# A change to a kernel

A Trainium2 kernel in raw Bass. Each change is traced through the code before it is run; then its result is given, and at the end why.

## The inputs

From the reference program:

~~~python
kernel_name = 'mk_adj_preln_d4_adj_r2_cad9c5'
~~~

The reference program's inputs, by name, type and shape:

~~~text
x: float32 [16, 512, 128]
adj: float32 [512, 512]
L0_gnn_W1: float32 [128, 128]
L0_gnn_b1: float32 [128]
L0_gnn_W2: float32 [128, 128]
L0_gnn_b2: float32 [128]
L1_gnn_Wg0: float32 [128, 128]
L1_gnn_bg0: float32 [128]
L1_gnn_Wg1: float32 [128, 128]
L1_gnn_bg1: float32 [128]
L1_gnn_Wih: float32 [4, 512, 128]
L1_gnn_Whh: float32 [4, 512, 128]
L1_gnn_bih: float32 [4, 512]
L1_gnn_bhh: float32 [4, 512]
L2_gnn_W1: float32 [256, 128]
L2_gnn_b1: float32 [256]
L2_gnn_g1: float32 [256]
L2_gnn_be1: float32 [256]
L2_gnn_W2: float32 [128, 256]
L2_gnn_b2: float32 [128]
L2_gnn_g2: float32 [128]
L2_gnn_be2: float32 [128]
L3_gnn_Wqkv: float32 [128, 384]
L3_gnn_Wo: float32 [128, 128]
~~~

## The kernel

This version passes the check below. Parts that the changes do not touch are left out, as marked.

~~~python
from contextlib import ExitStack, contextmanager
import concourse.bass as bass
from concourse import mybir
F32=mybir.dt.float32
ALU=mybir.AluOpType
ACT=mybir.ActivationFunctionType
AX=mybir.AxisListType
P=128
N=512
NT=N//P
class Steps:
    def __init__(self, sem, base=0):
        self.sem, self.base, self.n = sem, base, 0
    def inc(self, ins):
        self.n += 1
        ins.then_inc(self.sem, 1)
    def at(self):
        return self.base + self.n
def column(ap3, i):
    return ap3[:, :, bass.ds(i, 1)].rearrange("p t o -> p (t o)")
def constants(nc, sem, ident, ones, below, sub):
    filled=sem("filled"); shaped=sem("shaped")
    with nc.Block() as block:
        @block.gpsimd
        def _(pool):
# ... lines 26 to 29 left out
            nc.gpsimd.affine_select(out=below[:],in_=below[:],compare_op=ALU.is_gt,fill=0.0,base=-1,pattern=[[P,NT],[-1,N]],channel_multiplier=1).then_inc(shaped,1)
            nc.gpsimd.affine_select(out=sub[:],in_=sub[:],compare_op=ALU.is_equal,fill=0.0,base=-1,pattern=[[P,NT],[-1,N]],channel_multiplier=1).then_inc(shaped,1)
            pool.wait_ge(shaped,3)
def laplacian(nc, sem, psum, ident, adj_dram, adj, adjT, deg, L):
    with ExitStack() as c:
        sb1=lambda n,s: c.enter_context(nc.sbuf_tensor(n,s,F32))
# ... lines 36 to 38 left out
        with nc.Block() as block:
# ... lines 40 to 55 left out
            def _(act):
                for t in range(NT):
                    act.wait_ge(tr,t+1)
                    nc.scalar.copy(adjT[:,t,:],psum[t][:]).then_inc(copied,1)
                act.wait_ge(step,5+NT)
                nc.scalar.activation(st[:,4,:],st[:,3,:],ACT.Sqrt).then_inc(rt,1)
            @block.vector
            def _(v):
                k=Steps(step)
                def link(ins):
                    k.inc(ins); v.wait_ge(step,k.at())
                v.wait_ge(loaded,16)
                nc.vector.tensor_reduce(st[:,0,:],adj[:],AX.X,ALU.add).then_inc(step,1); k.n+=1
# ... lines 69 to 74 left out
                link(nc.vector.tensor_tensor(st[:,3,:],st[:,8,:],st[:,2,:],ALU.subtract))
# ... lines 76 to 79 left out
                link(nc.vector.reciprocal(st[:,5,:],st[:,4,:]))
# ... lines 81 to 83 left out
                link(nc.vector.reciprocal(st[:,6,:],st[:,5,:]))
# ... lines 85 to 92 left out
                    for b in (tmp,tmp2):
                        k.inc(nc.vector.scalar_tensor_tensor(out=b[:,t,t*P:(t+1)*P],in0=ident[:],scalar=st[:,3,t:t+1],in1=b[:,t,t*P:(t+1)*P],op0=ALU.mult,op1=ALU.add))
                v.wait_ge(bc,1)
                link(nc.vector.tensor_copy(row[:],psum[4][:]))
                for t in range(NT):
                    k.inc(nc.vector.scalar_tensor_tensor(out=L[:,t,:],in0=tmp[:,t,:],scalar=st[:,7,t:t+1],in1=row[:],op0=ALU.mult,op1=ALU.mult))
                    k.inc(nc.vector.tensor_tensor(LT[:,t,:],tmp2[:,t,:],row[:],ALU.mult))
                v.wait_ge(step,k.at())
                for t in range(NT):
                    link(nc.vector.scalar_tensor_tensor(out=L[:,t,:],in0=LT[:,t,:],scalar=st[:,7,t:t+1],in1=L[:,t,:],op0=ALU.mult,op1=ALU.add))
                for t in range(NT):
                    link(nc.vector.tensor_scalar(L[:,t,:],L[:,t,:],0.5,None,ALU.mult))
                for t in range(NT):
                    link(nc.vector.tensor_tensor(L[:,t,t*P:(t+1)*P],L[:,t,t*P:(t+1)*P],ident[:],ALU.subtract))
DIS=6+NT+8
PANEL=8
# ... lines 109 to 115 stand in the diff
    return v
def slot(m):
    return PANEL-1-m%PANEL if m//PANEL%2==0 else PANEL+m%PANEL
def pending(m):
    s=[slot(q) for q in range(max(1,PANEL*version(m)),m)]
# ... lines 121 to 150 stand in the diff
                pe.wait_ge(x_ready,1)
                for t in range(NT):
                    nc.tensor.matmul(MA[t][:],ident[:],A0[:,t,:],start=True,stop=True).then_inc(master,1)
                def transposed(p):
                    lo=G_+PANEL*(p%2)
                    for t in range(panel_block(p),NT):
                        ins=nc.tensor.transpose(GT[0:SPREAD+PANEL,t*P:(t+1)*P],XG[:,t,lo:lo+SPREAD+PANEL],ident[:])
                    ins.then_inc(gt_ps,1)
                def updated(p, t):
                    c0=PANEL*p
# ... lines 161 to 219 stand in the diff
                updated(p,NT-1)
                for t in range(NT):
                    pe.wait_ge(squares,t+1)
                    ins=nc.tensor.matmul(XR[:],ones[:],dsub[:,t,:],start=t==0,stop=t==NT-1)
                ins.then_inc(rest_ps,1)
            @block.scalar
            def _(act):
                def rows_copied(p):
                    c0=panel_block(p)*P
                    act.wait_ge(gt_ps,p+1)
                    nc.scalar.copy(gta[:,c0:N],GT[0:SPREAD+PANEL,c0:N]).then_inc(gt_copied,1)
                    for dst,src in ((0,SPREAD),(SPREAD,0)):
                        nc.scalar.activation(gtb[dst:dst+PANEL,c0:N],GT[src:src+PANEL,c0:N],ACT.Copy,scale=-1.0).then_inc(gt_copied,1)
                def tile_copied(p, t):
# ... lines 234 to 262 stand in the diff
            @block.vector
            def _(v):
# ... lines 265 to 388 stand in the diff
                for t in range(NT):
                    link(nc.vector.tensor_tensor(dsub[:,t],below[:,t],V[:,t],ALU.mult))
                    nc.vector.tensor_tensor(dsub[:,t],dsub[:,t],dsub[:,t],ALU.mult).then_inc(squares,1)
                v.wait_ge(rest_ps,1)
                link(nc.vector.tensor_scalar(rest,XR[:],0.0,None,ALU.is_gt))
                link(nc.vector.tensor_tensor(tau[:],tau[:],rest,ALU.mult))
                link(nc.vector.tensor_scalar(rest,rest,2.0,-1.0,ALU.mult,ALU.add))
                link(nc.vector.tensor_tensor(esub[:],esub[:],rest,ALU.mult))
                link(nc.vector.tensor_tensor(esub[:,1:N],esub[:,1:N],rest[:,0:N-1],ALU.mult))
def diagonal_rows(nc, sem, psum, ident, A_cols, esub, d, e, neg_d, neg_e2, bound, k_index):
    with ExitStack() as c:
        sb1=lambda n,s: c.enter_context(nc.sbuf_tensor(n,s,F32))
        blk=sb1("diag_blk",[P,NT,P]); dc=sb1("d_col",[P,NT]); ab=sb1("abs_de",[P,2,N]); mx=sb1("max_de",[P,2]); ki=c.enter_context(nc.sbuf_tensor("k_int",[P,NT],mybir.dt.int32))
        step=sem("diag_step"); bc=sem("diag_bc"); io=sem("diag_iota")
        with nc.Block() as block:
# ... lines 404 to 407 left out
            def _(pe):
                pe.wait_ge(step,NT+1)
                for t in range(NT):
                    ins=nc.tensor.matmul(psum[0][:,t*P:(t+1)*P],dc[:,t:t+1].broadcast_to([P,P]),ident[:],start=True,stop=True)
                ins.then_inc(bc,1)
            @block.vector
            def _(v):
                k=Steps(step)
                def link(ins):
                    k.inc(ins); v.wait_ge(step,k.at())
# ... lines 418 to 420 left out
                link(nc.vector.tensor_reduce(dc[:],blk[:],AX.X,ALU.add))
# ... lines 422 to 439 left out
UNROLL=16
LEVELS=5
LANES=1+LEVELS
LEAF=N>>LEVELS
PIVOT=1e-30
E2_MIN=1e-36
def eigenvalues(nc, sem, psum, ident, neg_d, neg_e2, bound, k_index, lam):
    with ExitStack() as c:
        sb1=lambda n,s: c.enter_context(nc.sbuf_tensor(n,s,F32))
# ... lines 449 to 457 left out
        with nc.Block() as block:
# ... lines 459 to 485 left out
            def _(act):
                def sweep(s):
                    for h in range(HALVES):
                        act.wait_ge(ready,s*HALVES+(h+1))
                        if h>=2: act.wait_ge(counted,s*HALVES+(h-1))
                        nc.scalar.activation(flag[:,h%2],ring[:,h%2].rearrange("p a u k -> p (a u k)"),ACT.Sign,bias=pivot[:,0:1]).then_inc(flagged,1)
# ... lines 492 to 494 left out
            def _(v):
                k=Steps(step)
                def link(ins):
                    k.inc(ins); v.wait_ge(step,k.at())
                def counts(s):
                    k.inc(nc.vector.memset(rr[:],0.0)); v.wait_ge(step,k.at())
                    nc.vector.memset(points_mark[:],0.0).then_inc(points,1)
                    v.sem_clear(swp); r=Steps(swp)
                    at=[0,0]
                    for h in range(HALVES):
                        v.wait_ge(xd_ready,s*HALVES+(h+1))
                        for u in range(UNROLL):
                            for op in range(2):
                                for dr in range(2):
                                    a=h*UNROLL+u
                                    slot=u if dr==0 else UNROLL-1-u
                                    if at[dr]: v.wait_ge(swp,at[dr])
                                    R,S=rr[:,dr],ring[:,h%2,dr,slot,:]
# ... lines 513 to 518 left out
                                if h and u==0 and op==0: nc.vector.memset(mark[:],0.0).then_inc(ready,1)
                    v.wait_ge(swp,r.at())
                    nc.vector.memset(mark[:],0.0).then_inc(ready,1)
# ... lines 522 to 548 left out
                with v.Fori(1,SWEEPS+1) as s:
                    v.sem_clear(step); k.n=0
# ... lines 551 to 561 left out
                v.sem_clear(step); k.n=0
# ... lines 563 to 566 left out
def eigenvectors(nc, sem, psum, ident, d, e, lam, Z, Zt):
    with ExitStack() as c:
        sb1=lambda n,s: c.enter_context(nc.sbuf_tensor(n,s,F32))
        LW=LANES*NT
# ... lines 571 to 573 left out
        c2=c.enter_context(ExitStack()); sb1=lambda n,s: c2.enter_context(nc.sbuf_tensor(n,s,F32))
# ... lines 575 to 578 left out
        DEEP=4
        LD=[[psum[2*i+dr][:,0:LEAF*LW] for dr in range(2)] for i in range(DEEP)]
        with nc.Block() as block:
# ... lines 582 to 592 left out
            def _(v):
                k=Steps(step)
                def link(ins):
                    k.inc(ins); v.wait_ge(step,k.at())
# ... lines 597 to 606 left out
                for l in range(1,LANES):
                    h=N>>l; n=(1<<l)-1; m=h//LEAF
                    k.inc(nc.vector.memset(ek[:,h:N:h,l],0.0))
                    cut=ea[:,h:N:h].unsqueeze(2).broadcast_to([P,n,NT])
# ... lines 611 to 619 left out
                for j in range(NL):
                    leaf=(j,NL-1-j)
                    v.wait_ge(ld_ready,j+1)
                    for u in range(LEAF):
                        for op in range(4):
                            for dr in range(2):
# ... lines 626 to 635 left out
                                elif op==0:
                                    less=LD[j%DEEP][dr][:,q*LW:(q+1)*LW] if u<LEAF-1 else end.rearrange("p l g -> p (l g)")
# ... lines 638 to 649 left out
def vectors_from_factors(nc, sem, psum, ident, d, e, lam, fac, ek, Z, Zt):
    with ExitStack() as c:
        sb1=lambda n,s: c.enter_context(nc.sbuf_tensor(n,s,F32))
# ... lines 653 to 655 left out
        step=sem("vec2_step"); io=sem("vec2_iota"); bc=sem("lam_bc"); sq=sem("norm2_ready"); rt=sem("norm_root"); zt_ready=sem("zt_ready"); zp=sem("z_ps")
        sc=lambda j: s4[:,j,:]
        MN,MXP,NRM,Y,R,INV,ZL,RHO,VU,VAL,ACTV,REM,SGN,T0,T1=range(15)
        with nc.Block() as block:
# ... lines 660 to 681 left out
            def _(v):
                k=Steps(step)
                def link(ins):
                    k.inc(ins); v.wait_ge(step,k.at())
# ... lines 686 to 733 left out
                for l in range(1,LANES):
# ... lines 735 to 737 left out
                    below=lambda b: b[:,:,h-1:N:2*h]
# ... lines 739 to 768 left out
def back_transform(nc, sem, psum, ident, V, tau, U, UT):
    with ExitStack() as c:
        sb1=lambda n,s: c.enter_context(nc.sbuf_tensor(n,s,F32))
# ... lines 772 to 828 left out
                def link(ins):
                    k.inc(ins); v.wait_ge(dv,k.at())
# ... lines 831 to 865 left out
def symmetric_eigenvectors(nc, sem, psum, ident, ones, adj_dram, adj, adjT, deg, U, UT):
    with ExitStack() as c:
# ... lines 868 to 871 left out
        A=UT; V=sb("V",[P,NT,N]); tau=sb("tau",[P,N]); d=sb("d",[P,N]); e=sb("e",[P,N+1]); lam=sb("lam",[P,NT])
# ... lines 873 to 875 left out
        below=sb("below",[P,NT,N]); sub=sb("sub",[P,NT,N])
# ... lines 877 to 894 left out
def load_parameters(nc, sem, psum, ident, prm, w):
    with ExitStack() as c:
        sb1=lambda n,s: c.enter_context(nc.sbuf_tensor(n,s,F32))
        rows=sb1("param_rows",[NROWS,P]); lw=[sb1("wih_in",[P,16,P]),sb1("whh_in",[P,16,P])]; w1=sb1("l2w1_in",[P,2,P]); w2=sb1("l2w2_in",[P,2*P])
        ld=sem("param_loaded"); tp=sem("param_ps"); ev=sem("param_done")
        with nc.Block() as block:
            @block.sync
            def _(sp):
# ... lines 903 to 907 left out
                for name,(r,k) in ROWS.items():
                    src=prm[name]
                    src=src.rearrange("a (g j) -> (a g) j",j=P) if len(src.shape)==2 else src.rearrange("(g j) -> g j",j=P)
# ... lines 911 to 950 left out
ROWS={"L1_gnn_bih":(0,16),"L1_gnn_bhh":(16,16),"L0_gnn_b1":(32,1),"L2_gnn_b1":(33,2),"L2_gnn_g1":(35,2),"L2_gnn_be1":(37,2),"L2_gnn_b2":(39,1),"L2_gnn_g2":(40,1),"L2_gnn_be2":(41,1),"L1_gnn_bg0":(42,1)}
NROWS=43
NLOADS=NT+len(ROWS)+4+6+2
def layernorm_relu(nc, sem, tag, X, H):
    with ExitStack() as c:
        sb1=lambda n,s: c.enter_context(nc.sbuf_tensor(n+tag,s,F32))
        bs=sb1("ln_bn",[P,NT,B,6]); st=sb1("ln_stats",[P,8,NT,B])
        stats=sem("ln_stats"+tag); step=sem("ln_step"+tag); vr=sem("ln_var"+tag); rt=sem("ln_root"+tag); co=sem("ln_coef"+tag); ou=sem("ln_out"+tag); last=sem("ln_last"+tag)
        MEAN,DIF,VAR,Y,Q,RS,NB=range(7)
        ACT_T=NT-1
        with nc.Block() as block:
# ... lines 962 to 964 left out
                def link(ins):
                    k.inc(ins); v.wait_ge(step,k.at())
# ... lines 967 to 1000 left out
            def _(act):
                def root(t):
# ... lines 1003 to 1015 left out
def two_layers(nc, sem, tag, psum, H, M1, W1, b1, bias1, W2, b2row, M2, X=None, HT=None):
    with ExitStack() as c:
        sb1=lambda n,s: c.enter_context(nc.sbuf_tensor(n+tag,s,F32))
        hs=sb1("h_in",[P,2,NT,D]); ag=sb1("agg",[P,2,N]); hd=sb1("hid",[P,2,N]); hb=sb1("hid_raw",[P,2,N]); os=sb1("lin2",[P,NT,GROUP,D])
        names=("staged","agg_ps","agg_sb","hid_ps","hid_biased","hid_sb","out_ps","out_sb","y_ps","y_sb")
        S={n:sem(n+tag) for n in names}
        NG=B//GROUP
        AGG,HID,OUT,Y=psum[0:2],psum[2:4],psum[4:6],psum[6:8]
# ... lines 1024 to 1127 left out
        sb1=lambda n,s: c.enter_context(nc.sbuf_tensor(n+tag,s,F32))
        gt=sb1("gates",[P,2,4,cols]); C=sb1("cell2",[P,2,cols]); th=sb1("tanh_c",[P,2,cols]); h2=sb1("state2",[P,2,cols]); fa=sb1("forget",[P,2,cols]); ia=sb1("input",[P,2,cols])
        gates_ps=sem("gates_ps"+tag); gates_sb=sem("gates_sb"+tag); cell=sem("cell"+tag); tc=sem("tanh_c"+tag); st=sem("state"+tag); outd=sem("window_out"+tag); loc=sem("lstm_step"+tag)
        I,F_,G,O=range(4)
# ... lines 1132 to 1208 left out
def add_transposed(nc, sem, tag, psum, ident, HT, X, scale=None, bias=None):
    with ExitStack() as c:
        sb1=lambda n,s: c.enter_context(nc.sbuf_tensor(n+tag,s,F32))
        q=sb1("ht_in",[P,2,N])
        stg=sem("ht_staged"+tag); tp=sem("ht_ps"+tag); ad=sem("ht_added"+tag)
        with nc.Block() as block:
            @block.scalar
            def _(act):
                with act.Fori(0,B//2) as j:
                    for u in range(2):
                        act.wait_ge(tp,j*2)
                        src=HT[:,bass.ds(j*2+u,1),:].rearrange("p o n -> p (o n)")
# ... lines 1221 to 1240 left out
        sb1=lambda n,s: c.enter_context(nc.sbuf_tensor(n,s,F32))
# ... lines 1242 to 1260 left out
                def link(ins):
                    k.inc(ins); v.wait_ge(step,k.at())
# ... lines 1263 to 1283 left out
        sb1=lambda n,s: c.enter_context(nc.sbuf_tensor(n,s,F32))
# ... lines 1285 to 1298 left out
                    def link(ins):
                        k.inc(ins); v.wait_ge(step,k.at())
# ... lines 1301 to 1386 left out
        sb1=lambda n,s: c.enter_context(nc.sbuf_tensor(n,s,F32))
# ... lines 1388 to 1390 left out
        S={n:sem("att_"+n) for n in names}
# ... lines 1392 to 1397 left out
                nc.gpsimd.tensor_copy(am[:],adj[:]).then_inc(S["masked"],1)
# ... lines 1399 to 1518 left out
    def sem(name):
        made.append(nc.alloc_semaphore(name=name)); return made[-1]
# ... lines 1521 to 1527 left out
        psum=[c.enter_context(nc.psum_tensor(f"ps{i}",[P,512],F32)) for i in range(8)]
        ident=sb("ident",[P,P]); ones=sb("ones",[P,P]); deg=sb("deg",[P,NT])
# ... lines 1530 to 1532 left out
        w={"X":sb("x",[P,NT,B,D]),"WihT":sb("WihT",[P,16,P]),"WhhT":sb("WhhT",[P,16,P]),"cols":sb("param_cols",[P,NROWS]),"L2W1T":sb("L2W1T",[P,2*P]),"L2W2T":sb("L2W2T",[P,2*P]),"gate_bias":sb("gate_bias",[P,2,16]),
           "L0_gnn_b2":sb("l0b2_row",[P,D]),"L1_gnn_bg1":sb("bg1_row",[P,D])}
# ... lines 1535 to 1538 left out
        X=w["X"]; H=sb("h",[P,NT,B,D]); cols=w["cols"]
# ... lines 1540 to 1572 left out
~~~

## The check

Each version is built for the chip and then run in the instruction-level simulator with its race detector on. The run must end, and the outputs must be finite and agree with the reference within bounds. A version can fail by a data race, a semaphore race, a deadlock, NaN or inf, wrong values, a read of memory that it has not written, or a refusal by the build. The simulator fills memory that was never written with NaN and refuses most reads of bytes that still belong to an earlier tile. The race detector takes semaphore waits and drains, with what follows from them, as order. Queue order serves between TensorE's matmuls and transposes, except in the row-tile case below; on another engine it does not order a compute instruction's write after an earlier compute instruction's read, whatever the distance. It also counts as data races, when nothing orders them, two engines on one PSUM bank and 32-partition quadrant, reads included; two matmuls from different row tiles of one tiling mode into one bank and quadrant; and two Pool instructions in which different Q7 cores both read or both write the same 16 partitions, the cores being counted from each operand's start partition. A wait on an engine's compute instruction covers its earlier compute instructions. Most reads of SBUF or PSUM bytes last written under another tensor's name are refused, padding included.

## Change 1, to the kernel above

~~~diff
--- before.py
+++ after.py
@@ -109,7 +109,8 @@
 DELTA=1e-12
 TINY=1e-30
 def panel_block(p): return PANEL*p//P
-def panel_lag(p): return (5,4,2,2)[panel_block(p)]
+def panel_lag(p): return (5,4,4,3)[panel_block(p)]
+def update_from(p): return (1,1,2,2)[panel_block(p)]
 def version(m):
     v=0
     while PANEL*(v+1)+panel_lag(v)<=m: v+=1
@@ -121,30 +122,38 @@
     return (min(s),max(s)+1) if s else None
 def copies_of(v):
     return sum(NT-panel_block(p) for p in range(v))
+def update_tile(m):
+    p=m//PANEL-1
+    if p<0: return None
+    t=panel_block(p)+m%PANEL-update_from(p)
+    return (p,t) if m%PANEL>=update_from(p) and t<NT else None
+def products(m):
+    return sum(1 for q in range(1,m+1) if pe_tiles(q))
+def pe_tiles(m):
+    b=m//P
+    if b==NT-1: return range(NT-1,NT)
+    return range(b+1,NT) if b<2 and not update_tile(m) else range(0)
 def tridiagonalise(nc, sem, psum, ident, ones, below, sub, A0, A1_, V, tau, esub):
     with ExitStack() as c:
         sb1=lambda n,s: c.enter_context(nc.sbuf_tensor(n,s,F32))
-        SPREAD=32; E_,X_,Y_,C_,G_=range(5); CW=G_+2*SPREAD
-        XG=sb1("vectors",[P,NT,CW]); prod=sb1("pair_products",[P,NT,2,2*PANEL]); gp=sb1("pair_parts",[P,2,2*PANEL]); cprod=sb1("correction_products",[P,2,NT,4*PANEL]); cor=sb1("correction",[P,2,NT])
-        sq=sb1("small_products",[P,2,NT]); nrm=sb1("norm_part",[P,1]); dp=sb1("dot_part",[P,1]); px=sb1("A_x_col",[P,NT]); xym=sb1("x_y_below",[P,NT,2]); xt=sb1("x_scaled",[P,NT]); yq=sb1("y_scaled",[P,NT]); pc=sb1("p_col",[P,NT]); ubh=sb1("half_bu",[P,NT])
-        junk=sb1("products",[P,NT,N]); s=sb1("refl",[P,2,16]); tiny=sb1("tiny",[P,1]); dsub=sb1("delta_sub",[P,NT,N])
+        SPREAD=32; E_,X_,Y_,C_,PC_,G_=range(6); CW=G_+2*SPREAD; SLOTS=2*PANEL
+        XG=sb1("vectors",[P,NT,CW]); prod=sb1("pair_products",[P,NT,2,SLOTS]); gp=sb1("norm_and_pair_parts",[P,1+2*SLOTS]); cprod=sb1("correction_products",[P,2,NT,2*SLOTS]); cor=sb1("correction",[P,2,NT])
+        sq=sb1("small_products",[P,3,NT]); dp=sb1("dot_parts",[P,2]); px=sb1("A_x_col",[P,NT]); xym=sb1("x_y_below",[P,NT,2]); xt=sb1("x_scaled",[P,NT]); yq=sb1("y_scaled",[P,NT]); ubh=sb1("half_bu",[P,NT]); hs=sb1("sub_signed",[P,NT])
+        junk=sb1("products",[P,NT,N]); s=sb1("refl",[P,2,10]); tiny=sb1("tiny",[P,1]); dsub=sb1("delta_sub",[P,NT,N])
         gta=sb1("pairs_rows",[SPREAD+PANEL,N]); gtb=sb1("pairs_rows_neg",[SPREAD+PANEL,N])
-        x_ready=sem("x_ready"); nrm_ready=sem("norm_part_ready"); gp_ready=sem("pair_parts_ready"); u_ready=sem("u_and_beta_ready"); y_ready=sem("y_ready"); c_ready=sem("A_col_ready"); dp_ready=sem("dot_part_ready"); w_ready=sem("w_ready"); ds=sem("dve_step"); e_ready=sem("unit_col_ready")
-        xrow_ps=sem("xrow_ps"); s2_ps=sem("s2_ps"); sel_ps=sem("alpha_and_rows_ps"); g_ps=sem("pair_dots_ps"); Ax_ps=sem("Ax_ps"); at_ps=sem("y_at_pivot_ps"); dot_ps=sem("u_dot_y_ps"); master=sem("A_in_psum"); gt_ps=sem("pairs_rows_ps"); up_ps=sem("A_updated_ps"); rest_ps=sem("rest_ps")
-        root=sem("root"); s2_kept=sem("s2_kept"); ub_ready=sem("bu_ready"); ubh_ready=sem("half_bu_ready"); kept=sem("refl_kept"); gt_copied=sem("pairs_rows_copied"); A_copied=sem("A_copied"); squares=sem("rest_squares")
+        x_ready=sem("x_ready"); nrm_ready=sem("norm_part_ready"); gp_ready=sem("pair_parts_ready"); h_ready=sem("sign_ready"); u_ready=sem("beta_ready"); y_ready=sem("y_ready"); c_ready=sem("A_col_ready"); dp_ready=sem("dot_parts_ready"); kap_ready=sem("kappa_ready"); pc_ready=sem("p_col_ready"); w_ready=sem("w_ready"); ds=sem("dve_step"); e_ready=sem("unit_col_ready")
+        xrow_ps=sem("xrow_ps"); s2_ps=sem("s2_ps"); sel_ps=sem("rows_ps"); g_ps=sem("pair_dots_ps"); Ax_ps=sem("Ax_ps"); dot_ps=sem("u_dots_ps"); master=sem("A_in_psum"); gt_ps=sem("pairs_rows_ps"); up_ps=sem("A_updated_ps"); rest_ps=sem("rest_ps")
+        root=sem("root"); hs_ready=sem("sub_signed_ready"); ub_ready=sem("bu_ready"); ubh_ready=sem("half_bu_ready"); kept=sem("refl_kept"); gt_copied=sem("pairs_rows_copied"); A_copied=sem("A_copied"); squares=sem("rest_squares")
         MA=psum[0:4]; XR,GT=psum[4:6]
-        LAST=N-1; PANELS=N//PANEL; TAIL=(NT-1)*P
-        NORM=psum[6][:,0:CW]; ROWS=psum[7][:,0:CW]
-        FREE0=P+panel_lag(P//PANEL-1)
-        shares=lambda m: m<FREE0
-        def gdot(m): return psum[7][:,2*CW:3*CW] if shares(m) else psum[0][:,0:CW] if m<TAIL else psum[1][:,0:CW]
-        def ax(m): return psum[5][:,0:1]
-        def dot_at(m): return (psum[6][:,CW:CW+2],psum[7][:,CW:CW+2]) if m<TAIL else (psum[0][:,0:2],None)
+        LAST=N-1; PANELS=N//PANEL; TAIL=(NT-1)*P; SEP=2*P
+        NG=psum[6][:,0:1+2*SLOTS]; ROWS=psum[7][:,0:CW]
         by_kind=lambda a: a[:,G_:CW].rearrange("p (e s) -> p e s",s=SPREAD)
+        halves=lambda a: a[:,1:1+2*SLOTS].rearrange("p (e s) -> p e s",s=SLOTS)
+        def pair_dots(m): return halves(psum[6]) if m<SEP else halves(psum[0]) if m<TAIL else by_kind(psum[1])
+        def dots(m): return psum[6][:,2+2*SLOTS:4+2*SLOTS] if m<TAIL else psum[0][:,0:2]
+        def ax(m): return psum[5][:,0:1] if m<TAIL else psum[0][:,2:3]
         A=(A0,A1_)
-        Y,R,H,T2,K_,E1,KAP,A1,M_,N2_,S_,TQ,T0,Q,S2C=range(15)
-        on_pe={0:range(1,NT),1:range(2,NT),2:range(0),3:range(3,NT)}
-        ax_count=lambda m: sum(1 for q in range(1,m+1) if on_pe[q//P])
+        Y,R,H,T2,N2_,S_,T0,Q,KAP,KAPH=range(10)
         with nc.Block() as block:
             @block.tensor
             def _(pe):
@@ -161,59 +170,55 @@
                     pe.wait_ge(gt_copied,3*p+3)
                     pe.wait_ge(A_copied,copies_of(p))
                     nc.tensor.matmul(MA[t][:,c0:N],gta[:,t*P:(t+1)*P],gtb[:,c0:N],start=False,stop=True,skip_group_check=True).then_inc(up_ps,1)
-                def update_tiles(m):
-                    p=m//PANEL-1; j=m%PANEL
-                    if p<0 or j==0 or j>=panel_lag(p): return [],[]
-                    tiles=list(range(panel_block(p),NT))
-                    if panel_lag(p)==2: return [(p,t) for t in tiles[:1]],[(p,t) for t in tiles[1:]]
-                    return [(p,tiles[j-1])],[]
+                def pivot(m): return ident[:,m%P:m%P+1].broadcast_to([P,P])
+                def last_slot(m): return G_+SPREAD+pending(m)[1] if pending(m) else G_
                 for m in range(1,N):
-                    b=m//P; a=A[version(m)%2]; L=pending(m); hi=G_+SPREAD+L[1] if L else G_
-                    at=ident[:,m%P:m%P+1].broadcast_to([P,P])
-                    between,after=update_tiles(m)
-                    DOT,AT=dot_at(m)
-                    def pairs_known():
-                        if m>1: pe.wait_ge(w_ready,m-1); pe.wait_ge(ub_ready,m-1)
+                    b=m//P; a=A[version(m)%2]; L=pending(m); tiles=pe_tiles(m)
                     def product():
-                        if not on_pe[b]: return
+                        if not tiles: return
                         pe.wait_ge(A_copied,copies_of(version(m)))
-                        if m>PANEL: pe.wait_ge(gt_copied,3*((m-1)//PANEL))
-                        for t in on_pe[b]:
-                            ins=nc.tensor.matmul(ax(m),a[:,t,(NT-1)*P:N],XG[:,t,X_:X_+1],start=t==on_pe[b][0],stop=t==NT-1)
+                        if b<NT-1 and m>PANEL: pe.wait_ge(gt_copied,3*((m-1)//PANEL))
+                        for t in tiles:
+                            ins=nc.tensor.matmul(ax(m),a[:,t,TAIL:N],XG[:,t,X_:X_+1],start=t==tiles[0],stop=t==NT-1)
                         ins.then_inc(Ax_ps,1)
                     pe.wait_ge(x_ready,m)
                     if b<NT-1:
                         for t in range(b,NT):
                             ins=nc.tensor.transpose(XR[:,t*P:(t+1)*P],XG[:,t,X_:X_+1].broadcast_to([P,P]),ident[:])
                         ins.then_inc(xrow_ps,1)
-                        pe.wait_ge(nrm_ready,m); pairs_known()
-                        nc.tensor.matmul(NORM[:,0:1],ones[:],nrm[:],start=True,stop=True).then_inc(s2_ps,1)
-                        nc.tensor.matmul(ROWS[:,X_:hi],at,XG[:,b,X_:hi],start=True,stop=True).then_inc(sel_ps,1)
-                        if L:
+                        if m>=SEP:
+                            pe.wait_ge(nrm_ready,m); pe.wait_ge(kap_ready,m-1)
+                            nc.tensor.matmul(NG[:,0:1],ones[:],gp[:,0:1],start=True,stop=True).then_inc(s2_ps,1)
+                        if m>1: pe.wait_ge(ub_ready,m-1); pe.wait_ge(w_ready,m-1)
+                        nc.tensor.matmul(ROWS[:,X_:last_slot(m)],pivot(m),XG[:,b,X_:last_slot(m)],start=True,stop=True).then_inc(sel_ps,1)
+                        if m<SEP:
+                            pe.wait_ge(nrm_ready,m)
+                            if m>1: pe.wait_ge(kap_ready,m-1); pe.wait_ge(gp_ready,m-1)
+                            nc.tensor.matmul(NG,ones[:],gp[:],start=True,stop=True).then_inc(s2_ps,1)
+                        else:
                             pe.wait_ge(gp_ready,m-1)
-                            nc.tensor.matmul(by_kind(gdot(m))[:,:,L[0]:L[1]],ones[:],gp[:,:,L[0]:L[1]],start=True,stop=True).then_inc(g_ps,1)
+                            nc.tensor.matmul(pair_dots(m),ones[:],halves(gp),start=True,stop=True).then_inc(g_ps,1)
                         product()
-                        for p,t in between: updated(p,t)
+                        if update_tile(m): updated(*update_tile(m))
                         pe.wait_ge(dp_ready,m)
-                        nc.tensor.matmul(DOT[:,0:1],ones[:],dp[:],start=True,stop=True).then_inc(dot_ps,1)
-                        pe.wait_ge(c_ready,m)
-                        nc.tensor.matmul(AT,at,XG[:,b,Y_:Y_+2],start=True,stop=True).then_inc(at_ps,1)
+                        nc.tensor.matmul(dots(m),ones[:],dp[:],start=True,stop=True).then_inc(dot_ps,1)
                     else:
                         xx=XG[:,NT-1,X_:X_+1].broadcast_to([P,P])
                         pe.wait_ge(e_ready,m-TAIL+1)
-                        if m==TAIL: pairs_known()
-                        nc.tensor.matmul(NORM[:,0:2],xx,XG[:,NT-1,E_:X_+1],start=True,stop=True).then_inc(s2_ps,1)
-                        pairs_known()
-                        if L: nc.tensor.matmul(by_kind(gdot(m))[:,:,L[0]:L[1]],xx,by_kind(XG[:,NT-1,:])[:,:,L[0]:L[1]],start=True,stop=True).then_inc(g_ps,1)
-                        nc.tensor.matmul(ROWS[:,X_:hi],at,XG[:,NT-1,X_:hi],start=True,stop=True).then_inc(sel_ps,1)
+                        if m==TAIL: pe.wait_ge(kap_ready,m-1)
+                        nc.tensor.matmul(NG[:,0:2],xx,XG[:,NT-1,E_:X_+1],start=True,stop=True).then_inc(s2_ps,1)
+                        pe.wait_ge(ub_ready,m-1); pe.wait_ge(w_ready,m-1)
+                        nc.tensor.matmul(pair_dots(m)[:,:,L[0]:L[1]],xx,by_kind(XG[:,NT-1,:])[:,:,L[0]:L[1]],start=True,stop=True).then_inc(g_ps,1)
                         product()
-                        for p,t in between: updated(p,t)
+                        if update_tile(m): updated(*update_tile(m))
                         pe.wait_ge(y_ready,m)
-                        nc.tensor.matmul(DOT,V[:,NT-1,m-1:m].broadcast_to([P,P]),XG[:,NT-1,Y_:Y_+2],start=True,stop=True).then_inc(dot_ps,1)
+                        nc.tensor.matmul(dots(m),V[:,NT-1,m-1:m].broadcast_to([P,P]),XG[:,NT-1,Y_:Y_+2],start=True,stop=True).then_inc(dot_ps,1)
+                    if TAIL<=m+1<N:
+                        pe.wait_ge(ub_ready,m); pe.wait_ge(pc_ready,m)
+                        nc.tensor.matmul(ROWS[:,PC_:last_slot(m+1)],pivot(m+1),XG[:,NT-1,PC_:last_slot(m+1)],start=True,stop=True).then_inc(sel_ps,1)
                     if m>=PANEL and m%PANEL==0:
                         pe.wait_ge(ub_ready,m)
                         transposed(m//PANEL-1)
-                    for p,t in after: updated(p,t)
                 p=PANELS-1
                 pe.wait_ge(w_ready,LAST); pe.wait_ge(ub_ready,LAST)
                 transposed(p)
@@ -234,29 +239,27 @@
                     c0=PANEL*(p-p%2)
                     act.wait_ge(up_ps,copies_of(p)+(t-panel_block(p)+1))
                     nc.scalar.copy(A[(p+1)%2][:,t,c0:N],MA[t][:,c0:N]).then_inc(A_copied,1)
-                def updated_tiles(m):
-                    p=m//PANEL-1; j=m%PANEL
-                    if p<0 or j==0 or j>=panel_lag(p): return []
-                    tiles=list(range(panel_block(p),NT))
-                    return [(p,t) for t in (tiles if panel_lag(p)==2 else tiles[j-1:j])]
                 for m in range(1,N):
                     i=m-1; b=m//P; sl=slice(b,NT); u=m%2; U_=G_+slot(m); wide=b<NT-1
+                    new_rows=m>PANEL and m%PANEL==1
                     if wide:
                         act.wait_ge(x_ready,m)
-                        nc.scalar.activation(sq[:,u,sl],XG[:,sl,X_],ACT.Square,accum_out=nrm[:]).then_inc(nrm_ready,1)
-                    if m>PANEL and m%PANEL==1: rows_copied(m//PANEL-1)
+                        nc.scalar.activation(sq[:,2,sl],XG[:,sl,X_],ACT.Square,accum_out=gp[:,0:1]).then_inc(nrm_ready,1)
+                    if new_rows and m<SEP: rows_copied(m//PANEL-1)
                     act.wait_ge(s2_ps,m)
-                    S2=NORM[:,0:1] if wide else NORM[:,1:2]
-                    nc.scalar.activation(s[:,u,Y:Y+1],S2,ACT.Sqrt,bias=tiny[:,0:1]).then_inc(root,1)
-                    nc.scalar.copy(s[:,u,S2C:S2C+1],S2).then_inc(s2_kept,1)
+                    nc.scalar.activation(s[:,u,Y:Y+1],NG[:,0:1] if wide else NG[:,1:2],ACT.Sqrt,bias=tiny[:,0:1]).then_inc(root,1)
                     if TAIL<=m+1<N: nc.scalar.copy(XG[:,NT-1,E_:E_+1],ident[:,(m+1)%P:(m+1)%P+1]).then_inc(e_ready,1)
+                    if not wide:
+                        act.wait_ge(h_ready,m-TAIL+1)
+                        nc.scalar.activation(hs[:,sl],sub[:,sl,i],ACT.Copy,scale=s[:,u,H:H+1]).then_inc(hs_ready,1)
+                    if new_rows and m>=SEP: rows_copied(m//PANEL-1)
+                    if update_tile(m): tile_copied(*update_tile(m))
                     act.wait_ge(u_ready,m)
-                    nc.scalar.activation(XG[:,sl,U_],V[:,sl,i],ACT.Copy,scale=s[:,u,T0:T0+1]).then_inc(ub_ready,1)
+                    if wide: nc.scalar.activation(XG[:,sl,U_],V[:,sl,i],ACT.Copy,scale=s[:,u,T0:T0+1]).then_inc(ub_ready,1)
+                    act.wait_ge(ub_ready,m)
+                    nc.scalar.activation(ubh[:,sl],XG[:,sl,U_],ACT.Copy,scale=-0.5).then_inc(ubh_ready,1)
                     nc.scalar.copy(tau[:,i:i+1],s[:,u,T0:T0+1]).then_inc(kept,1)
                     nc.scalar.copy(esub[:,i:i+1],s[:,u,S_:S_+1]).then_inc(kept,1)
-                    act.wait_ge(ub_ready,m)
-                    nc.scalar.activation(ubh[:,sl],XG[:,sl,U_],ACT.Copy,scale=-0.5).then_inc(ubh_ready,1)
-                    for p,t in updated_tiles(m): tile_copied(p,t)
                 p=PANELS-1
                 rows_copied(p); tile_copied(p,NT-1)
                 act.wait_ge(A_copied,copies_of(PANELS)); act.wait_ge(kept,2*LAST)
@@ -265,124 +268,164 @@
                 k=Steps(ds)
                 def link(ins):
                     k.inc(ins); v.wait_ge(ds,k.at())
-                k.inc(nc.vector.memset(XG[:],0.0)); k.inc(nc.vector.memset(tiny[:],TINY))
+                k.inc(nc.vector.memset(XG[:],0.0)); k.inc(nc.vector.memset(tiny[:],TINY)); k.inc(nc.vector.memset(gp[:],0.0))
                 k.inc(nc.vector.memset(gta[:],0.0)); k.inc(nc.vector.memset(gtb[:],0.0))
                 for b_ in (V[:],tau[:,N-1:N],esub[:,N-1:N]): k.inc(nc.vector.memset(b_,0.0))
                 link(nc.vector.tensor_scalar(dsub[:],sub[:],DELTA,None,ALU.mult))
                 link(nc.vector.tensor_tensor(xt[:],sub[:,:,0],below[:,:,0],ALU.add))
                 link(nc.vector.tensor_tensor(xt[:],A0[:,:,0],xt[:],ALU.mult))
                 nc.vector.tensor_tensor(XG[:,:,X_],xt[:],dsub[:,:,0],ALU.add).then_inc(x_ready,1)
-                kap_at=[0]
+                def close(q):
+                    w=q%2; sl=slice(q//P,NT); early=TAIL<=q+1<N
+                    col=lambda j: s[:,w,j:j+1]
+                    v.wait_ge(dot_ps,q)
+                    nc.vector.scalar_tensor_tensor(out=col(KAP),in0=col(S_),scalar=dots(q)[:,1:2],in1=dots(q)[:,0:1],op0=ALU.mult,op1=ALU.add).then_inc(kap_ready,1)
+                    if q<TAIL: p_col(q)
+                    v.wait_ge(ubh_ready,q)
+                    if q>=PANEL and q%PANEL==0: v.wait_ge(gt_ps,q//PANEL)
+                    v.wait_ge(pc_ready,q)
+                    if early:
+                        v.wait_ge(kap_ready,q)
+                        k.inc(nc.vector.tensor_scalar(col(KAPH),col(KAP),-0.5,None,ALU.mult)); half_at=k.at()
+                        v.wait_ge(sel_ps,q+1)
+                    v.wait_ge(kap_ready,q)
+                    nc.vector.scalar_tensor_tensor(out=XG[:,sl,G_+SPREAD+slot(q)],in0=ubh[:,sl],scalar=col(KAP),in1=XG[:,sl,PC_],op0=ALU.mult,op1=ALU.add).then_inc(w_ready,1)
+                    if early:
+                        v.wait_ge(ds,half_at)
+                        k.inc(nc.vector.scalar_tensor_tensor(out=ROWS[:,G_+SPREAD+slot(q):G_+SPREAD+slot(q)+1],in0=col(KAPH),scalar=ROWS[:,G_+slot(q):G_+slot(q)+1],in1=ROWS[:,PC_:PC_+1],op0=ALU.mult,op1=ALU.add))
+                def p_col(q):
+                    sl=slice(q//P,NT)
+                    v.wait_ge(y_ready,q); v.wait_ge(c_ready,q)
+                    nc.vector.scalar_tensor_tensor(out=XG[:,sl,PC_],in0=XG[:,sl,C_],scalar=s[:,q%2,S_:S_+1],in1=XG[:,sl,Y_],op0=ALU.mult,op1=ALU.add).then_inc(pc_ready,1)
                 def step(m):
-                    i=m-1; b=m//P; sl=slice(b,NT); NB=NT-b; u=m%2; a=A[version(m)%2]; L=pending(m); wide=b<NT-1
+                    i=m-1; b=m//P; sl=slice(b,NT); NB=NT-b; u=m%2; a=A[version(m)%2]; L=pending(m); wide=b<NT-1; tiles=pe_tiles(m)
                     col=lambda j: s[:,u,j:j+1]
                     x,y,cc=XG[:,sl,X_],XG[:,sl,Y_],XG[:,sl,C_]
-                    ALPHA=ROWS[:,X_:X_+1] if wide else NORM[:,0:1]
-                    S2=NORM[:,0:1] if wide else NORM[:,1:2]
-                    DOT,AT=dot_at(m)
+                    ALPHA=ROWS[:,X_:X_+1] if wide else NG[:,0:1]
+                    S2=NG[:,0:1] if wide else NG[:,1:2]
                     n=L[1]-L[0] if L else 0
                     pairs=lambda: XG[:,sl,G_:CW].rearrange("p t (e s) -> p t e s",s=SPREAD)[:,:,:,L[0]:L[1]]
                     longs=[]
                     if wide:
                         longs=[(t,N) for t in range(b,NT-1)]
-                        if not on_pe[b]: longs.append((NT-1,N))
-                        elif on_pe[b][0]*P>m: longs.append((NT-1,on_pe[b][0]*P))
-                    both=len(longs)==NB and bool(on_pe[b])
+                        if not tiles: longs.append((NT-1,N))
+                        elif tiles[0]*P>m: longs.append((NT-1,tiles[0]*P))
+                    done={}
+                    def mark(name, ins):
+                        k.inc(ins); done[name]=k.at()
+                    def after(*names):
+                        v.wait_ge(ds,max(done[name] for name in names))
                     def multiply(count):
                         for _ in range(min(count,len(longs))):
                             t,hi=longs.pop(0)
-                            k.inc(nc.vector.tensor_tensor_reduce(out=junk[:,t,m:hi],in0=XR[:,m:hi],in1=a[:,t,m:hi],scale=1.0,scalar=0.0,op0=ALU.mult,op1=ALU.add,accum_out=px[:,t:t+1]))
-                    def pair_of(q):
-                        w=q%2; qb=slice(q//P,NT)
-                        v.wait_ge(ubh_ready,q)
-                        if q>=PANEL and q%PANEL==0: v.wait_ge(gt_ps,q//PANEL)
-                        nc.vector.scalar_tensor_tensor(out=XG[:,qb,G_+SPREAD+slot(q)],in0=ubh[:,qb],scalar=s[:,w,KAP:KAP+1],in1=pc[:,qb],op0=ALU.mult,op1=ALU.add).then_inc(w_ready,1)
-                    if m>1:
-                        if (m-1)//P<NT-1:
-                            q=m-1; w=q%2; D2,C1=dot_at(q)[1][:,0:1],dot_at(q)[1][:,1:2]
-                            v.wait_ge(at_ps,q)
-                            link(nc.vector.scalar_tensor_tensor(out=s[:,w,E1:E1+1],in0=s[:,w,S_:S_+1],scalar=C1,in1=D2,op0=ALU.mult,op1=ALU.add))
-                            link(nc.vector.scalar_tensor_tensor(out=s[:,w,KAP:KAP+1],in0=s[:,w,E1:E1+1],scalar=s[:,w,S_:S_+1],in1=dot_at(q)[0][:,0:1],op0=ALU.mult,op1=ALU.add))
-                        else: v.wait_ge(ds,kap_at[0])
-                        pair_of(m-1)
-                    if wide and L:
-                        v.wait_ge(x_ready,m); v.wait_ge(w_ready,m-1); v.wait_ge(ub_ready,m-1)
-                        link(nc.vector.tensor_tensor(prod[:,sl,:,0:n],pairs(),x.unsqueeze(2).unsqueeze(3).broadcast_to([P,NB,2,n]),ALU.mult))
-                        nc.vector.tensor_reduce(gp[:,:,L[0]:L[1]],prod[:,sl,:,0:n].rearrange("p t e s -> p e s t"),AX.X,ALU.add).then_inc(gp_ready,1)
-                    if wide:
-                        v.wait_ge(xrow_ps,m); v.wait_ge(A_copied,copies_of(version(m)))
-                        multiply(2)
-                    def correct():
+                            mark("Ax",nc.vector.tensor_tensor_reduce(out=junk[:,t,m:hi],in0=XR[:,m:hi],in1=a[:,t,m:hi],scale=1.0,scalar=0.0,op0=ALU.mult,op1=ALU.add,accum_out=px[:,t:t+1]))
+                    def inverse():
+                        v.wait_ge(root,m)
+                        mark("R",nc.vector.reciprocal(col(R),col(Y)))
+                    def sign():
+                        v.wait_ge(sel_ps,m)
+                        mark("H",nc.vector.tensor_scalar(col(H),ALPHA,0.0,0.5,ALU.is_ge,ALU.subtract))
+                    def signed_sub():
+                        after("H")
+                        mark("hs",nc.vector.tensor_scalar(hs[:,sl],sub[:,sl,i],col(H),None,ALU.mult))
+                    def twice_norm():
+                        after("R")
+                        mark("T2",nc.vector.scalar_tensor_tensor(out=col(T2),in0=col(R),scalar=S2,in1=col(Y),op0=ALU.mult,op1=ALU.add))
+                    def shift():
+                        after("T2","H")
+                        mark("S",nc.vector.tensor_tensor(col(S_),col(T2),col(H),ALU.mult))
+                    def by_dots():
                         if not L: return
-                        v.wait_ge(g_ps,m-1); v.wait_ge(sel_ps,m)
-                        for q,vals in enumerate((gdot(m),ROWS)):
-                            other=by_kind(vals)[:,::-1,L[0]:L[1]]
-                            k.inc(nc.vector.tensor_tensor(cprod[:,q,sl,0:2*n].rearrange("p t (e s) -> p t e s",e=2),pairs(),other.unsqueeze(1).broadcast_to([P,NB,2,n]),ALU.mult))
-                    v.wait_ge(root,m)
-                    k.inc(nc.vector.reciprocal(col(R),col(Y))); r_at=k.at()
-                    multiply(1)
-                    if wide:
+                        if m<SEP: v.wait_ge(root,m)
+                        else: v.wait_ge(g_ps,m-SEP+1)
+                        mark("cy",nc.vector.tensor_tensor(cprod[:,0,sl,0:2*n].rearrange("p t (e s) -> p t e s",e=2),pairs(),pair_dots(m)[:,::-1,L[0]:L[1]].unsqueeze(1).broadcast_to([P,NB,2,n]),ALU.mult))
+                    def by_rows():
+                        if not L: return
                         v.wait_ge(sel_ps,m)
-                        if shares(m) and L: v.wait_ge(g_ps,m-1)
-                    else: v.wait_ge(s2_kept,m)
-                    k.inc(nc.vector.tensor_scalar(col(H),ALPHA,0.0,0.5,ALU.is_ge,ALU.subtract))
-                    v.wait_ge(ds,r_at); v.wait_ge(s2_kept,m)
-                    k.inc(nc.vector.scalar_tensor_tensor(out=col(T2),in0=col(R),scalar=col(S2C),in1=col(Y),op0=ALU.mult,op1=ALU.add)); t2_at=k.at()
-                    multiply(1)
-                    if wide: correct(); prod_at=k.at()
-                    v.wait_ge(ds,t2_at)
-                    k.inc(nc.vector.scalar_tensor_tensor(out=col(A1),in0=col(T2),scalar=col(H),in1=ALPHA,op0=ALU.mult,op1=ALU.add))
-                    k.inc(nc.vector.tensor_tensor(col(S_),col(T2),col(H),ALU.mult)); s_at=k.at()
-                    multiply(4)
-                    if not wide: correct(); prod_at=k.at()
-                    cor_at=0
-                    if L:
-                        v.wait_ge(ds,prod_at)
-                        k.inc(nc.vector.tensor_reduce(cor[:,:,sl],cprod[:,:,sl,0:2*n],AX.X,ALU.add)); cor_at=k.at()
-                    v.wait_ge(ds,s_at)
-                    k.inc(nc.vector.scalar_tensor_tensor(out=V[:,sl,i],in0=sub[:,sl,i],scalar=col(S_),in1=x,op0=ALU.mult,op1=ALU.add)); v_at=k.at()
-                    def denominators():
-                        k.inc(nc.vector.tensor_tensor(col(M_),col(A1),col(S2C),ALU.mult))
-                        k.inc(nc.vector.tensor_tensor(col(N2_),col(A1),col(S_),ALU.mult)); return k.at()
+                        mark("cc",nc.vector.tensor_tensor(cprod[:,1,sl,0:2*n].rearrange("p t (e s) -> p t e s",e=2),pairs(),by_kind(ROWS)[:,::-1,L[0]:L[1]].unsqueeze(1).broadcast_to([P,NB,2,n]),ALU.mult))
+                    def corrections():
+                        if not L: return
+                        after("cy","cc")
+                        mark("cor",nc.vector.tensor_reduce(cor[:,:,sl],cprod[:,:,sl,0:2*n],AX.X,ALU.add))
+                    def reflector():
+                        if b==0:
+                            after("S")
+                            mark("V",nc.vector.scalar_tensor_tensor(out=V[:,sl,i],in0=sub[:,sl,i],scalar=col(S_),in1=x,op0=ALU.mult,op1=ALU.add))
+                        else:
+                            if wide: after("T2","hs")
+                            else: v.wait_ge(hs_ready,m-TAIL+1); after("T2")
+                            mark("V",nc.vector.scalar_tensor_tensor(out=V[:,sl,i],in0=hs[:,sl],scalar=col(T2),in1=x,op0=ALU.mult,op1=ALU.add))
+                    def add_product():
+                        if tiles and wide and tiles[0]*P>m:
+                            v.wait_ge(Ax_ps,products(m))
+                            after("Ax")
+                            mark("Ax",nc.vector.tensor_tensor(px[:,NT-1:NT],px[:,NT-1:NT],ax(m),ALU.add))
                     def less(out, in0, t, q):
                         if L: return nc.vector.tensor_tensor(out,in0,cor[:,q,t],ALU.subtract)
                         return nc.vector.tensor_copy(out,in0)
-                    if on_pe[b]: v.wait_ge(Ax_ps,ax_count(m))
-                    if both:
-                        v.wait_ge(ds,v_at-1)
-                        k.inc(nc.vector.tensor_tensor(px[:,NT-1:NT],px[:,NT-1:NT],ax(m),ALU.add)); v_at=k.at()
-                    if not wide: den_at=denominators(); v.wait_ge(ds,v_at); v.wait_ge(ds,cor_at)
-                    else: v.wait_ge(ds,v_at)
-                    cut=NT if wide and (both or not on_pe[b]) else NT-1
-                    if not wide: k.inc(less(cc,a[:,sl,m],sl,1)); c_at=k.at()
-                    if cut>b and cut<NT: k.inc(less(XG[:,b:cut,Y_],px[:,b:cut],slice(b,cut),0))
-                    src=px[:,b:NT] if cut==NT else ax(m)
-                    lo=b if cut==NT else NT-1
-                    less(XG[:,lo:NT,Y_],src,slice(lo,NT),0).then_inc(y_ready,1)
+                    def column_of_A():
+                        if L: after("cor")
+                        less(cc,a[:,sl,m],sl,1).then_inc(c_ready,1)
+                    def matrix_times_x():
+                        if wide: after(*(("Ax","cor") if L else ("Ax",)))
+                        else: v.wait_ge(Ax_ps,products(m)); after("cor")
+                        less(y,px[:,sl] if wide else ax(m),sl,0).then_inc(y_ready,1)
+                    def dot_parts():
+                        v.wait_ge(y_ready,m); after("V")
+                        k.inc(nc.vector.tensor_tensor_reduce(out=sq[:,0,sl],in0=V[:,sl,i],in1=y,scale=1.0,scalar=0.0,op0=ALU.mult,op1=ALU.add,accum_out=dp[:,0:1]))
+                        v.wait_ge(c_ready,m)
+                        nc.vector.tensor_tensor_reduce(out=sq[:,1,sl],in0=V[:,sl,i],in1=cc,scale=1.0,scalar=0.0,op0=ALU.mult,op1=ALU.add,accum_out=dp[:,1:2]).then_inc(dp_ready,1)
+                    def denominator():
+                        after("S")
+                        mark("N2",nc.vector.scalar_tensor_tensor(out=col(N2_),in0=col(S_),scalar=ALPHA,in1=col(S_),op0=ALU.add,op1=ALU.mult))
+                    def inverses():
+                        after("N2")
+                        nc.vector.reciprocal(s[:,u,T0:T0+2],s[:,u,N2_:N2_+2]).then_inc(u_ready,1)
+                    def masked():
+                        v.wait_ge(y_ready,m)
+                        mark("xym",nc.vector.tensor_tensor(xym[:,sl],XG[:,sl,X_:Y_+1],below[:,sl,i].unsqueeze(2).broadcast_to([P,NB,2]),ALU.mult))
+                    def scaled():
+                        after("xym"); v.wait_ge(u_ready,m)
+                        mark("xt",nc.vector.tensor_scalar(xt[:,sl],xym[:,sl,0],col(T0),col(Q),ALU.mult,ALU.mult))
+                        mark("yq",nc.vector.scalar_tensor_tensor(out=yq[:,sl],in0=xym[:,sl,1],scalar=col(Q),in1=dsub[:,sl,m],op0=ALU.mult,op1=ALU.subtract))
+                    if m>1: close(m-1)
                     if wide:
-                        v.wait_ge(y_ready,m)
-                        nc.vector.tensor_tensor_reduce(out=sq[:,1-u,sl],in0=V[:,sl,i],in1=y,scale=1.0,scalar=0.0,op0=ALU.mult,op1=ALU.add,accum_out=dp[:]).then_inc(dp_ready,1)
-                        less(cc,a[:,sl,m],sl,1).then_inc(c_ready,1)
-                        den_at=denominators()
-                    else: v.wait_ge(ds,den_at)
-                    if wide: v.wait_ge(ds,den_at)
-                    nc.vector.reciprocal(s[:,u,TQ:TQ+3],s[:,u,M_:M_+3]).then_inc(u_ready,1)
-                    v.wait_ge(y_ready,m)
-                    link(nc.vector.tensor_tensor(xym[:,sl],XG[:,sl,X_:Y_+1],below[:,sl,i].unsqueeze(2).broadcast_to([P,NB,2]),ALU.mult))
-                    v.wait_ge(u_ready,m)
-                    k.inc(nc.vector.tensor_tensor(xt[:,sl],xym[:,sl,0],col(TQ).broadcast_to([P,NB]),ALU.mult))
-                    k.inc(nc.vector.scalar_tensor_tensor(out=yq[:,sl],in0=xym[:,sl,1],scalar=col(Q),in1=dsub[:,sl,m],op0=ALU.mult,op1=ALU.subtract)); yq_at=k.at()
-                    if wide: v.wait_ge(c_ready,m)
-                    k.inc(nc.vector.scalar_tensor_tensor(out=pc[:,sl],in0=cc,scalar=col(S_),in1=y,op0=ALU.mult,op1=ALU.add))
-                    v.wait_ge(dot_ps,m); v.wait_ge(ds,yq_at)
+                        if L:
+                            v.wait_ge(ub_ready,m-1); v.wait_ge(x_ready,m); v.wait_ge(w_ready,m-1)
+                            link(nc.vector.tensor_tensor(prod[:,sl,:,0:n],pairs(),x.unsqueeze(2).unsqueeze(3).broadcast_to([P,NB,2,n]),ALU.mult))
+                            nc.vector.tensor_reduce(halves(gp)[:,:,L[0]:L[1]],prod[:,sl,:,0:n].rearrange("p t e s -> p e s t"),AX.X,ALU.add).then_inc(gp_ready,1)
+                        v.wait_ge(A_copied,copies_of(version(m))); v.wait_ge(xrow_ps,m)
+                        if b==0:
+                            multiply(2); inverse(); sign(); multiply(1); twice_norm(); multiply(2)
+                            by_dots(); by_rows(); shift(); add_product(); corrections(); reflector()
+                            matrix_times_x(); column_of_A()
+                        elif b==1:
+                            multiply(3); sign(); inverse(); signed_sub(); by_dots(); twice_norm(); by_rows()
+                            add_product(); corrections(); reflector()
+                            matrix_times_x(); column_of_A(); shift()
+                        else:
+                            multiply(2); inverse(); sign(); twice_norm(); signed_sub(); by_rows(); by_dots()
+                            reflector(); corrections(); shift()
+                            matrix_times_x(); column_of_A()
+                        dot_parts(); denominator(); masked(); inverses(); scaled()
+                    else:
+                        by_rows(); inverse()
+                        nc.vector.tensor_scalar(col(H),ALPHA,0.0,0.5,ALU.is_ge,ALU.subtract).then_inc(h_ready,1)
+                        by_dots(); twice_norm(); corrections()
+                        v.wait_ge(h_ready,m-TAIL+1); after("T2")
+                        mark("S",nc.vector.tensor_tensor(col(S_),col(T2),col(H),ALU.mult))
+                        reflector(); column_of_A(); matrix_times_x()
+                        denominator(); masked(); inverses(); p_col(m)
+                        v.wait_ge(u_ready,m); after("V")
+                        nc.vector.tensor_scalar(XG[:,sl,G_+slot(m)],V[:,sl,i],col(T0),None,ALU.mult).then_inc(ub_ready,1)
+                        scaled()
                     if m<LAST:
-                        nc.vector.scalar_tensor_tensor(out=XG[:,sl,X_],in0=xt[:,sl],scalar=DOT[:,0:1],in1=yq[:,sl],op0=ALU.mult,op1=ALU.subtract).then_inc(x_ready,1)
-                    if not wide:
-                        k.inc(nc.vector.scalar_tensor_tensor(out=col(KAP),in0=col(S_),scalar=DOT[:,1:2],in1=DOT[:,0:1],op0=ALU.mult,op1=ALU.add)); kap_at[0]=k.at()
-                        if m==LAST: v.wait_ge(ds,k.at()); pair_of(m)
+                        after("yq"); v.wait_ge(dot_ps,m)
+                        nc.vector.scalar_tensor_tensor(out=XG[:,sl,X_],in0=xt[:,sl],scalar=dots(m)[:,0:1],in1=yq[:,sl],op0=ALU.mult,op1=ALU.subtract).then_inc(x_ready,1)
                 for m in range(1,N):
-                    if m%64==0: v.wait_ge(ds,k.at()); v.sem_clear(ds); k.n=0; kap_at[0]=0
+                    if m%64==0: v.wait_ge(ds,k.at()); v.sem_clear(ds); k.n=0
                     step(m)
+                close(LAST)
                 v.wait_ge(A_copied,copies_of(PANELS)); v.wait_ge(kept,2*LAST); v.wait_ge(ds,k.at())
                 v.sem_clear(ds); k.n=0
                 rest=junk[:,0]
~~~

### Trace

1. The hunks in order.
 - Lag table: `panel_lag` becomes (5,4,4,3); `update_from` is new.
 - Helpers: `update_tile`, `products` and `pe_tiles` replace `on_pe`, `ax_count` and the update lists.
 - Buffers: XG gains column PC_; gp becomes [P,33] (norm plus 2x16 pairs); sq has 3 rows; dp has 2 columns; hs is new; nrm and pc go; s shrinks to 10 columns.
 - Semaphores: h_ready, kap_ready, pc_ready and hs_ready arrive; s2_kept and at_ps go.
 - PSUM: NG in bank 6 columns 0:33, dots at 34:36, ROWS in bank 7, later pair dots in banks 0 and 1, ax in bank 5 or bank 0.
 - TensorE, ScalarE and VectorE loops are rewritten, with `close(q)` for the pair.

2. Do the update slots match the lags? For block 0, from=1 and tiles 0..3 fall at m%8=1..4; lag 5 lets version p+1 start at residue 5. Block 1: tiles 1..3 at residues 1..3, lag 4. Block 2: from=2, tiles 2,3 at residues 2,3, lag 4. Block 3: tile 3 at residue 2, lag 3. `update_tile(m)` calls `panel_block(p)` with p=m//8-1, so the last panel of a block is updated under its own block. Each tile is complete before its lag.

3. Are pair slots safe under the longer lag? `pending(m)` covers at most 8+4=12 pairs (block 0), 11 or 12 elsewhere, in 16 folded slots. Panel 0 occupies slots 7..0 and panel 1 occupies 8..15. Slot reuse comes at m=16, after version 1 began at m=13, with the transpose of panel 0 at m=8 done; `close` waits `gt_ps` at panel ends. At m=20, version(20)=1, and q runs 8..19: slots 8..15 and 7..4, a contiguous 4..15. Closed.

4. Is gp read unwritten? `memset(gp[:],0.0)` covers all 33 columns, incremented on ds and followed by a `link` whose wait covers earlier VectorE instructions. ScalarE writes gp[:,0:1] after x_ready>=1, which follows that link. For m=1, L is None, so NG multiplies zeros and no `gp_ready` wait is made. For m=2, pending(2) gives q=1 and one `gp_ready`; TensorE waits m-1=1. One increment per wide m>1 keeps `gp_ready` at m-1.

5. Can ScalarE overwrite gp[:,0] at m+1 while TensorE reads it? It waits x_ready m+1, which follows dot_ps m, after s2_ps m on TensorE. For m>=SEP, the halves(gp) matmul also precedes dots. Closed. The gp halves at m+1 come after `dot_ps` too.

6. Bank 6 for m<SEP: NG is written after kap_ready m-1, gp_ready m-1 and nrm_ready. VectorE reads NG via `by_dots` after `root`, which orders after s2_ps. ScalarE's Sqrt reads bank 6 at s2_ps m. Does VectorE meet it? `twice_norm` waits R, which waits root; `by_dots` in blocks 0 and 1 waits root or follows `inverse`. The dots matmul (bank 6) waits dp_ready, which follows by_dots via y_ready and V. kap_ready m-1 guards the NG write against VectorE's read of dots(m-1). The x write reading dots is covered by x_ready m. VectorE's S2 read precedes dp through T2.

7. Bank 7: ROWS is written after w_ready m-1. VectorE readers are ALPHA in `sign`, `by_rows`, and `denominator` (scalar=ALPHA). `denominator` at m-1 is ordered by ds marks; x_ready m waits yq, later than N2 in the queue, and a wait on a VectorE instruction covers earlier ones. Closed.

8. SEP=256, so for m in 256..383 pair_dots is halves(psum[0]). MA[0] is psum[0]; is it still needed? Panel p with panel_block 0 or 1 updates tile t>=block; tile 0's last update is p=15 at m=128+4=132. Its ScalarE copy (`tile_copied`) is done before A_copied version 16. Bank 0 is free at 256. For m>=384, psum[1] holds pair dots; MA[1] last updates at p=31, m=256+1=257. Closed. `pair_dots` in the tail uses by_kind of columns 6:70, size 64, matching the matmul's [:,:,L] slice.

9. Bank 0 in the tail: dots at 0:2 and ax at column 2. The ax matmul at m precedes dots on the queue. Its zero-region clear from start=True touches bits, not data, and each is a complete group. VectorE reads ax after Ax_ps(products(m)); the dots matmul waits y_ready m, after that read. The next ax write waits e_ready, x_ready m+1, after x reads dots[0]; but `close(m)` reads dots(m)[:,0:2] for KAP. Does TensorE's ax write at m+1 wait kap_ready m? It waits w_ready m, which follows kap. Closed. At m=384, kap_ready 383 and w_ready are both waited before it.

10. Tail ROWS: at m=383 `TAIL<=m+1<N` writes ROWS[:,PC_:...] for 384, after pc_ready 383. Where is pc 383 made? `close(383)` calls `p_col(q)` after its `kap_ready`, then waits `sel_ps,q+1`. sel_ps counts: wide m=1..383 give 383, this matmul gives 384; matches. Its X_ column is no longer needed, as ALPHA is NG. last_slot(384) covers pending(384), including q=383, whose w half is stale in XG: `close` then overwrites ROWS slot from KAPH=-0.5 kap, bu and pc. TensorE reading XG up to the w slot while VectorE writes it: VectorE waits sel_ps first. Stale slots hold old values or memset zero, finite.

11. Does that TensorE read at m+1 see earlier pairs? w_ready m-1 was waited by TensorE at m (tail: explicit; 383: m>1). Good. XG[:,NT-1] only. ROWS update by VectorE and the next ROWS matmul at m+1: it waits pc_ready m+1, later in VectorE's queue. `by_rows` in the tail must see the ROWS update: the instruction increments ds through k.inc, but `by_rows` waits only `sel_ps,m`, already met.

12. Is there another wait between that write and `by_rows`? After `close(m-1)` in the tail, step goes straight to `by_rows(); inverse()`. `by_rows` reads `by_kind(ROWS)[:,::-1,L[0]:L[1]]`, which includes slot(m-1) of the w half, just written. Also `pairs()` reads XG's w slot, written with `w_ready` and not waited by VectorE after. `sel_ps,m` was incremented by a TensorE matmul issued before both writes, so it implies neither. At m=384, `v.wait_ge(sel_ps,384)` passes at once. `v.wait_ge(ds,half_at)` precedes the ROWS write and so orders KAPH only; the w write precedes KAPH? No: KAPH is issued before the w write, so half_at does not cover it.

13. Does m%64==0 help at 384? `if m%64==0: v.wait_ge(ds,k.at())` runs before `step(m)`, hence before close. At m=385 there is no such wait. So the ROWS write and its read are adjacent VectorE instructions with no semaphore. The Trainium skill's vector-engine page says the DRAIN does not make a same-engine read-after-write safe and AWS's compiler treats it as needing a semaphore. The check states queue order serves between TensorE's matmuls and transposes, except in the row-tile case; for other engines it excuses a read after a write nowhere, naming only write-after-read as unordered whatever the distance.

14. Is the read-after-write perhaps tolerated at distance? The kernel's wide branch waits `w_ready,m-1` before `pairs()`, right after the same write, and every `after` and `link` closes read-after-write. Here the ROWS write is immediately in front, distance one, with the w write one instruction earlier. A distance allowance would not obviously cover distance one: a tail of a tile just written was measured stale.

15. Remaining places. `inverses` reciprocates N2_,S_ (4,5) into T0,Q (6,7): both precede with `after("N2")` and N2 follows S. KAP 8, KAPH 9 fit 10. ScalarE tail: hs waits h_ready m-383, the reflector waits hs_ready likewise. ScalarE's rows_copied for m<SEP precedes s2_ps; gt_ps p+1 was issued at the end of m-1, no cycle. `hs` in block 1 is written after the previous V read, ordered through x_ready and marks.

16. Forecast: counts, slots and banks close; the gap in step 12 is on the path of every tail step and independent of schedule. A data race on ROWS in bank 7 (or XG's w slot) between `close(m-1)` and `by_rows()` at m=384 is the fault to expect first. The doubt is whether the detector counts such adjacent VectorE accesses as ordered.

Verdict before the run: it fails with a data race (chance of passing: 30 in 100).

### Result

The version failed with a data race.

~~~text
RaceCondition: Single-core race (core 0)
READ(vectors) without proper synchronization with prior op WRITE(vectors) which is DVE instruction #12336, but this READ is only synchronized with DVE instructions through #12335.
Prior Instruction I-37267 : DVE TensorScalarPtr wait:S[kappa_ready]>=383 out=[dt.float32@vectors_set+190:[[276, 128], [69, 2]]] in=[dt.float32@half_bu_set+2:[[4, 128], [1, 2]], dt.float32@refl_set+18:[[20, 128], [1, 1]], dt.float32@vectors_set+142:[[276, 128], [69, 2]]] op0=AluOpType.mult reverse0=False op1=AluOpType.add reverse1=False apply_transpose=False is_tensor_scalar_addr=False is_scalar_tensor_tensor=True is_tensor_tensor_scan=False negate_second_output=False  update:S[w_ready]++1
Current Instruction I-37271 : DVE TensorTensor wait:S[rows_ps]>=384 out=[dt.float32@correction_products_set+224:[[256, 128], [1, 16]]] in=[dt.float32@vectors_set+220:[[276, 128], [32, 2], [1, 8]], dt.float32@ps7_set+45:[[512, 128], [-32, 2], [1, 8]]] op=AluOpType.mult  update:S[dve_step]++1
~~~

## Trying a fix

Step 12 found it: `close(383)` writes the pair column as DVE #12336 (I-37267, `w_ready`), and `by_rows` reads it as I-37271 ordered only through #12335. One wait on the later ROWS update covers that write, ROWS itself in bank 7, and `p_col` overwriting PC_.

~~~diff
--- before.py
+++ after.py
@@ -293,5 +293,5 @@
                     if early:
                         v.wait_ge(ds,half_at)
-                        k.inc(nc.vector.scalar_tensor_tensor(out=ROWS[:,G_+SPREAD+slot(q):G_+SPREAD+slot(q)+1],in0=col(KAPH),scalar=ROWS[:,G_+slot(q):G_+slot(q)+1],in1=ROWS[:,PC_:PC_+1],op0=ALU.mult,op1=ALU.add))
+                        link(nc.vector.scalar_tensor_tensor(out=ROWS[:,G_+SPREAD+slot(q):G_+SPREAD+slot(q)+1],in0=col(KAPH),scalar=ROWS[:,G_+slot(q):G_+slot(q)+1],in1=ROWS[:,PC_:PC_+1],op0=ALU.mult,op1=ALU.add))
                 def p_col(q):
                     sl=slice(q//P,NT)
~~~

`link` makes the same increment and waits for it, so every tail step from m=384 starts after the w column and the ROWS update, and after all earlier VectorE work. No count changes, and the awaited instruction needs nothing later, so no deadlock arises. The remaining risk is a second fault in the rewritten tail, which the run had barely entered; its TensorE and ScalarE waits appear to close. Chance of passing: 82 in 100.

The patched version passed the check.

The run confirms that `link` on the ROWS update removes the reported race and that no other fault shows in the tail; the patched version was not run on a chip. It cures the fault: the wait stands directly before `by_rows()`, its first reader, so it adds no order beyond need, and only the unsafe overlap goes. A wait placed at the head of the tail branch would serve too.

## Why change 1 failed

The deciding rule, from the message and the Trainium skill's vector-engine page: VectorE queue order does not make a read after a write safe.

The old kernel was protected: `pairs_known()` made TensorE wait `w_ready` before the `sel_ps` matmul, and `correct()` waited `sel_ps`. The new matmul runs earlier.

On a chip the reported pair is unclear: the ROWS write lies between, and that page measured one intervening op removing the staleness. The adjacent ROWS pair has no such op; harm there is likely, not run.

The trace in hindsight. Step 12 decided it, naming both the XG slot and the ROWS slot. Step 16 put ROWS first; the message names XG.

Step 8 is false in "tile 0's last update is p=15 at m=128+4=132": t=0 falls at residue 1, m=129; 132 is tile 3. Its "columns 6:70" is false too: with G_=5 and CW=69, `by_kind` takes columns 5:69. Neither slip affects the verdict.

Step 16's doubt is settled: the detector does not accept VectorE queue order here, even with an instruction between. The ROWS pair was not reported; the patched version orders it by the same wait. No deciding step rested on left-out lines.

To carry over. When a matmul is moved ahead of the write it used to wait for, recheck each VectorE read that relied on that matmul's semaphore, and where no other wait covers the VectorE write, put one before the read, on that write or on a later VectorE compute instruction, or an explicit drain.
